# A change to a kernel

A Trainium2 kernel in raw Bass. Each change is traced through the code before it is run; then its result is given, and at the end why.

## The inputs

The reference program's inputs, by name, type and shape:

~~~text
x: float32 [3125, 128]
src: int32 [50000]
dst: int32 [50000]
edge_attr_64: float32 [50000, 64]
edge_type_6: int32 [50000]
L0_gnn_W1l: float32 [128, 128]
L0_gnn_b1: float32 [128]
L0_gnn_W1r: float32 [128, 128]
L0_gnn_W2l: float32 [128, 128]
L0_gnn_b2: float32 [128]
L0_gnn_W2r: float32 [128, 128]
L1_gnn_nw1: float32 [128, 128]
L1_gnn_nb1: float32 [128]
L1_gnn_nw2: float32 [128, 128]
L1_gnn_nb2: float32 [128]
L1_gnn_ew1: float32 [64, 128]
L1_gnn_eb1: float32 [128]
L1_gnn_ew2: float32 [128, 128]
L1_gnn_eb2: float32 [128]
L1_gnn_m0w1: float32 [384, 128]
L1_gnn_m0b1: float32 [128]
L1_gnn_m0w2: float32 [128, 128]
L1_gnn_m0b2: float32 [128]
L1_gnn_m1w1: float32 [384, 128]
L1_gnn_m1b1: float32 [128]
L1_gnn_m1w2: float32 [128, 128]
L1_gnn_m1b2: float32 [128]
L1_gnn_aw1: float32 [128, 128]
L1_gnn_ab1: float32 [128]
L1_gnn_aw2: float32 [128, 128]
L1_gnn_ab2: float32 [128]
L2_gnn_W_l: float32 [6, 128, 128]
L2_gnn_W_r: float32 [6, 128, 128]
L2_gnn_b: float32 [6, 128]
L2_gnn_emb: float32 [6, 128]
L2_gnn_gamma: float32 [128]
L2_gnn_beta: float32 [128]
L3_gnn_W: float32 [128, 128]
L3_gnn_b: float32 [128]
~~~

## The kernel

This version passes the check below. Parts that the changes do not touch are left out, as marked.

~~~python
from contextlib import ExitStack
import concourse.bass as bass
from concourse import mybir
from concourse.alu_op_type import AluOpType as ALU
F32 = mybir.dt.float32
I32 = mybir.dt.int32
ACT = mybir.ActivationFunctionType
AX_X = mybir.AxisListType.X
DVE_ENGINE = (mybir.EngineType.DVE,)
PE_ENGINE = (mybir.EngineType.PE,)
P = 128
N_NODES = 3125
N_EDGES = 50000
D = 128
D_EDGE = 64
TYPES = 6
EPS = 1e-5
NB = -(-N_NODES // P)
NPAD = NB * P
SORT_GROUPS = 7
SORT_BODY = 4 * SORT_GROUPS
EC = -(-N_EDGES // P // SORT_BODY) * SORT_BODY
SORT_ITERS = EC // SORT_BODY
EPAD = EC * P
NCH = -(-(N_EDGES + NB * (P - 1)) // P // 16) * 16
NS = NCH * P
BODY = 16
HALF = BODY // 2
PAIRS = BODY // 2
ITERS = NCH // BODY
# ... lines 31 to 36 stand in the diff
ACCW = D + TYPES
ARENA = 36800
GROUPS = -(-NB // 4)
assert NCH % BODY == 0 and NCH // 4 <= P
assert NCH * P >= N_EDGES + NB * (P - 1) - (P - 1)
WEIGHTS = [("w1l", D), ("w1r", D), ("w2l", D), ("w2r", D), ("nw1", D), ("nw2", D), ("aw1", D), ("aw2", D),
           ("ewa", D), ("ewb", D), ("ew2t", D), ("w3", D), ("m0w1", 3 * D), ("m0w2", D), ("m1w1", 3 * D), ("m1w2", D),
# ... lines 44 to 47 left out
def columns(parts):
    at, out = 0, {}
    for name, n in parts:
        out[name] = (at, at + n)
        at += n
    return out, at
# ... lines 54 to 56 left out
def gnn_kernel(nc, src, dst, etype, x, ea, wpack, rows, out):
    ctx = ExitStack()
    with ctx:
# ... lines 60 to 64 left out
        hb_dram = nc.dram_tensor("backward_messages", (2 * NS, HB), F32).ap()
# ... lines 66 to 69 left out
        blk_dram = nc.dram_tensor("chunk_blocks", (2, NCH), I32).ap()
# ... lines 71 to 81 left out
        iota128 = sb("iota128", [P, P])
# ... lines 83 to 95 left out
        blkrow = sb("block_of_chunk", [1, 2, NCH], I32)
# ... lines 97 to 107 left out
        gring = sb("gather_index_ring", [P, BODY], I32)
        pring = sb("scatter_index_ring", [P, BODY], I32)
        lane_row = sb("blank_slot_rows", [P, NCH])
# ... lines 111 to 128 left out
        ea_sb = take(SORT_BODY * D_EDGE).rearrange("p (g f) -> p g f", g=SORT_GROUPS)
# ... lines 130 to 132 left out
        hb_blank = take(HB)
        meta = onehot_b.rearrange("p b e -> p (b e)")[:, 0:NCH * FIELDS].rearrange("p (c r) -> p c r", r=FIELDS)
        top[0] = 0
        acc = take(NB * ACCW).rearrange("p (b f) -> p b f", b=NB)
        nodes = [take(NB * D).rearrange("p (b f) -> p b f", b=NB) for _ in range(4)]
        nA, nB, nC, nD = nodes
        gathered = take(PAIRS * 2 * 2 * D)
        gat_sb = gathered.rearrange("p (n k f) -> p n k f", n=PAIRS, k=2)
# ... lines 141 to 146 stand in the diff
        ot_sb = take(4 * 2 * P).rearrange("p (n f) -> p n f", n=4)
        pre = take(2 * 2 * (2 * D + 2)).rearrange("p (n k f) -> p n k f", n=2, k=2)
        hf_sb = take(2 * 2 * D).rearrange("p (n k f) -> p n k f", n=2, k=2)
        hb_sb = take(PAIRS * 2 * HB).rearrange("p (n k f) -> p n k f", n=PAIRS, k=2)
        e_sb = take(2 * HALF * D).rearrange("p (h c f) -> p h c f", h=2, f=D)
        hb_in = take(4 * 4 * HB).rearrange("p (q c r) -> p q c r", q=4, r=HB)
        c6 = take(2 * TYPES).rearrange("p (k t) -> p k t", k=2)
        def flat(node):
            return node.rearrange("p b f -> p (b f)")
        banks = [ctx.enter_context(nc.psum_tensor(f"bank{i}", [P, 512], F32)) for i in range(8)]
        tr_ps, pre_ps, sum_ps, back_ps = banks[0:2], banks[2:6], banks[6:8], banks[2:6]
# ... lines 158 to 171 left out
        ea_in = [sem(f"ea_in{g}") for g in range(SORT_GROUPS)]
        ea_turned = sem("ea_turned")
        ea_turned_out = sem("ea_turned_out")
        e_hid = sem("e_hid")
        e_hid_out = sem("e_hid_out")
        e_mm = sem("e_mm")
        rec_ready = sem("rec_ready")
# ... lines 179 to 190 left out
        counted = {"mm": 0, "act": 0, "dve": 0}
        class Stage:
            def __init__(self, groups, taker):
                self.groups, self.mm, self.out = groups, stage_mm, stage_out[taker]
                self.mm0, self.out0 = counted["mm"], counted[taker]
                counted["mm"] += groups
# ... lines 197 to 199 left out
        S = {name: Stage(groups, taker) for name, groups, taker in [
            ("xT", GROUPS, "act"), ("aggT", GROUPS, "act"), ("h1", GROUPS, "act"), ("h1T", GROUPS, "act"),
            ("agg2T", GROUPS, "act"), ("o0", GROUPS, "dve"), ("x1T", GROUPS, "act"), ("nh", GROUPS, "act"),
            ("emb", GROUPS, "act"),
            ("uw0", TABLE_GROUPS, "act"), ("accT0", GROUPS, "act"), ("new0", GROUPS, "dve"),
            ("ah0", GROUPS, "act"), ("emb0", GROUPS, "act"),
# ... lines 206 to 220 left out
        rec_out = [[sent_from[g]] for g in range(SORT_GROUPS - 1)] + [sent_from[SORT_GROUPS - 1:SORT_GROUPS + 1]]
        assert SORT_GROUPS + 1 == PAIRS
        def per_body(g):
            return 16 * 4 // len(rec_out[g])
        class Linear:
            def __init__(self, name, number, rows_dram, index, counts=False, weighted=False, stored=0):
# ... lines 227 to 231 left out
                self.gathered = gathered_into
                self.onehot = sem(name + "_onehot")
                self.mm = sem(name + "_mm")
                self.added = sem(name + "_added")
        class Message:
            def __init__(self, m, stored):
                self.m, self.stored = m, stored
                self.idx_ready, self.pos_ready = sem(f"m{m}_index_ready"), sem(f"m{m}_slots_ready")
                self.gathered, self.gathered0 = gathered_into, (2 + m) * PER_PASS
                self.sent = sent_from
                self.sent0 = [per_body(min(n, SORT_GROUPS - 1)) * SORT_ITERS + m * PER_PASS for n in range(PAIRS)]
                self.loaded = [sem(f"m{m}_loaded{h}") for h in range(2)]
                self.onehot = sem(f"m{m}_onehot")
                self.turned = sem(f"m{m}_turned")
                self.turned_out = sem(f"m{m}_turned_out")
                self.pre = sem(f"m{m}_pre")
                self.half = sem(f"m{m}_half_summed")
                self.summed = sem(f"m{m}_summed")
                self.relu = sem(f"m{m}_relu")
                self.mm = sem(f"m{m}_mm")
                self.added = sem(f"m{m}_added")
                self.c6 = sem(f"m{m}_c6")
                self.b_in = [sem(f"b{m}_in{q}") for q in range(4)]
                self.b_onehot = {who: sem(f"b{m}_onehot_{who}") for who in ("act", "pool", "dve")}
                self.b_squares = sem(f"b{m}_squares")
                self.b_mm = sem(f"b{m}_mm")
                self.b_added = sem(f"b{m}_added")
        HOT_BY = {"act": [0, 2, 4, 6], "pool": [1, 5], "dve": [3, 7]}
        def hot_count(who, i, n):
            return i * len(HOT_BY[who]) + (HOT_BY[who].index(n) + 1)
        pass_a = Linear("a", 0, x, srcidx, counts=True)
        pass_b = Linear("b", 1, h1_dram, srcidx, stored=16)
        layers = [Message(0, 48), Message(1, 80)]
        pass_c = Linear("c", 4, y_dram, yidx, weighted=True, stored=80)
        pass_d = Linear("d", 5, x3_dram, srcidx, stored=96)
# ... lines 267 to 277 stand in the diff
            sp.dma_start(key_i[:, 0, :], src).then_inc(keys_in, 16)
            sp.dma_start(key_i[:, 1, :], dst).then_inc(keys_in, 16)
            sp.dma_start(type_i, etype).then_inc(keys_in, 16)
            sp.dma_start(w_sb[:, :], wpack).then_inc(w_in, 16)
            sp.dma_start(r_sb[:, :], rows).then_inc(w_in, 16)
            for k, name in enumerate(SPREAD):
                a, b = R_AT[name]
                sp.dma_start(spread[:, k, :], rows[0:1, a:b].to_broadcast([P, D])).then_inc(w_in, 16)
            sp.wait_ge(blanks, 3)
            sp.dma_start(rec_by_lane, rec_blank.unsqueeze(1).to_broadcast([P, NCH, REC])).then_inc(blanks_out, 16)
# ... lines 288 to 291 left out
            for g in range(SORT_GROUPS):
                load_features(g, g * 4 * D_EDGE)
            sp.dma_start(hb_by_lane.rearrange("p (c r) -> p c r", r=HB),
                         hb_blank.unsqueeze(1).to_broadcast([P, NCH, HB])).then_inc(hb_blanks_out, 16)
            with sp.Fori(0, SORT_ITERS - 1) as i:
                for g in range(SORT_GROUPS):
                    sp.wait_ge(ea_turned, i * SORT_GROUPS + (g + 1))
                    load_features(g, (i + 1) * (SORT_BODY * D_EDGE) + g * 4 * D_EDGE)
            sp.wait_ge(map_ready, 2)
            for k in range(2):
                sp.dma_start(blk_dram[k].rearrange("(q c) -> q c", c=4),
                             ints[0:NCH // 4, k, 0:4]).then_inc(map_out, 16)
            sp.wait_ge(map_out, 32)
            sp.dma_start(blkrow[0:1, :, :], blk_dram.rearrange("(a k) c -> a k c", a=1)).then_inc(map_in, 16)
            for g in range(SORT_GROUPS):
                for sent in rec_out[g]:
                    sp.wait_ge(sent, per_body(g) * SORT_ITERS)
            for k in range(4):
                part = slice(k * NCH // 4, (k + 1) * NCH // 4)
# ... lines 311 to 316 left out
            for L in layers:
# ... lines 318 to 326 left out
                with sp.Fori(0, LASTI) as i:
                    for h in range(2):
                        sp.wait_ge(L.half, i * PAIRS + (4 * h + 4))
                        load_half(h, (i + 1) * BODY + h * HALF)
                for n in range(PAIRS):
                    sp.wait_ge(L.sent[n], L.sent0[n] + PER_PASS)
                def load_quad(q, col):
                    sp.dma_start(hb_in[:, q, :, :].rearrange("p c r -> p (c r)"),
                                 hb_by_lane[:, bass.ds(col, 4 * HB)]).then_inc(L.b_in[q], 16)
                for q in range(4):
# ... lines 337 to 343 stand in the diff
                sp.wait_ge(S["y"].out, S["y"].out0 + 2 * b + 2)
                sp.dma_start(y_v[:, b, :], y_ring[:, b % 8, :]).then_inc(y_out[b % 8], 16)
            sp.wait_ge(ready["hT"], 1)
            sp.dma_start(x3_dram.rearrange("(b p) f -> p b f", p=P), nA).then_inc(tables, 16)
            sp.wait_ge(out_done, 1)
            full = N_NODES // P
            sp.dma_start(out[0:full * P, :].rearrange("(b p) f -> p b f", p=P), nC[:, 0:full, :])\
# ... lines 351 to 354 left out
        def _(pool):
# ... lines 356 to 360 left out
            pool.iota(iota128[:, :], [[1, P]], base=0, channel_multiplier=0,
# ... lines 362 to 370 left out
            pool.iota(lane_row[:, :], [[1, NCH]], base=NS, channel_multiplier=NCH,
                      allow_small_or_imprecise_dtypes=True).then_inc(lane_rows, 1)
            pool.wait_ge(const_links, 4)
            pool.memset(rec_blank[:, EW + 1:EW + 2], -1.0).then_inc(blanks, 1)
            pool.memset(hb_blank[:, D:D + 1], -1.0).then_inc(blanks, 1)
            pool.affine_select(out=ident[:, :], in_=ident[:, :], compare_op=ALU.not_equal, fill=1.0,
                               base=0, pattern=[[-1, P]], channel_multiplier=1).then_inc(consts, 1)
            pool.affine_select(out=tri[:, :], in_=ones[:, :], compare_op=ALU.is_ge, fill=0.0,
                               base=-1, pattern=[[1, P]], channel_multiplier=-1).then_inc(consts, 1)
# ... lines 380 to 391 stand in the diff
                            out=rec_dram, out_offset=bass.IndirectOffsetOnAxis(ap=srow[:, e:e + 1], axis=0),
                            in_=staging[:, e, :], in_offset=None).then_inc(rec_out[g][e % len(rec_out[g])], 16)
            def gather(p, rows, n, wide):
                for k in range(2):
                    pool.indirect_dma_start(
                        out=gat_sb[:, n, k, 0:wide], out_offset=None, in_=rows,
                        in_offset=bass.IndirectOffsetOnAxis(ap=gring[:, 2 * n + k:2 * n + k + 1], axis=0))\
                        .then_inc(p.gathered[n], 16)
            def linear(p):
                if p.stored:
                    pool.wait_ge(tables, p.stored)
                def body(i, prev):
                    for n in range(PAIRS):
                        if n % 4 == 0:
# ... lines 406 to 412 stand in the diff
                with pool.Fori(0, LASTI) as j:
                    body(j + 1, j)
            def message(L):
                def send(n, i):
# ... lines 417 to 423 stand in the diff
                            out=hb_dram,
                            out_offset=bass.IndirectOffsetOnAxis(ap=pring[:, 2 * n + k:2 * n + k + 1], axis=0),
                            in_=hb_sb[:, n, k, :], in_offset=None).then_inc(L.sent[n], 16)
                def body(i, prev):
                    for n in range(PAIRS):
                        if n % 4 == 0:
# ... lines 430 to 436 stand in the diff
                            send(n - 3, i)
                        elif prev is not None:
                            send(n + 5, prev)
                pool.wait_ge(tables, L.stored)
                body(0, None)
                with pool.Fori(0, LASTI) as j:
                    body(j + 1, j)
# ... lines 444 to 458 stand in the diff
            linear(pass_b)
            for L in layers:
                message(L)
                onehots_by_source(L)
            for h in range(8):
                pool.wait_ge(y_out[h], 16 * len(range(h, NB, 8)))
# ... lines 465 to 467 left out
        def _(act):
            def evacuate(name, dst_t, func=ACT.Copy, bias=None):
                st = S[name]
                for g in range(GROUPS):
                    act.wait_ge(st.mm, st.mm0 + g + 1)
                    src_ps = banks[g % 4][:, 0:width(g)]
                    if bias is None:
                        act.activation(span(dst_t, g), src_ps, func).then_inc(st.out, 1)
                    else:
                        act.activation(span(dst_t, g), src_ps, func, bias=bias).then_inc(st.out, 1)
# ... lines 478 to 487 stand in the diff
                                              scale=-1.0, bias=hb_in[:, n // 2, 2 * (n % 2) + k, D:D + 1])
                    last.then_inc(L.b_squares, 1)
# ... lines 490 to 499 stand in the diff
                    for at in range(len(mine)):
                        squares(i, at)
                        if at:
                            relu_of(i, at - 1)
                    relu_of(i, len(mine) - 1)
            def norm(k):
# ... lines 506 to 510 left out
            act.wait_ge(consts, 8)
            act.wait_ge(w_in, 16 * (2 + len(SPREAD)))
            act.wait_ge(fold_mm, 1)
            for m in range(2):
                act.activation(wca[:, m, 0, :], W(f"m{m}w1", 2 * D, D), ACT.Copy)
                act.activation(wca[:, m, 1, :], W(f"m{m}w1", 0, D), ACT.Copy)
                act.activation(c_row[0:1, m, :], banks[1][0:1, 256 + m * D:256 + (m + 1) * D], ACT.Copy)
# ... lines 518 to 528 stand in the diff
                for g in range(SORT_GROUPS):
                    features_out(i, g)
                    hidden_out(i, g)
            evacuate("xT", nB)
            evacuate("aggT", nC)
            evacuate("h1", nD, ACT.Relu)
            evacuate("h1T", nB)
# ... lines 536 to 540 left out
            for L in layers:
                m = L.m
                st = S[f"uw{m}"]
                for g in range(st.groups):
                    n = min(2, NB - 2 * g)
                    act.wait_ge(st.mm, st.mm0 + g + 1)
                    act.activation(lt[:, 2 * g:2 * g + n, :].rearrange("p b f -> p (b f)"),
                                   banks[g % 4][:, 0:n * 2 * D], ACT.Copy).then_inc(st.out, 1)
                def turned_out(n, count):
                    act.wait_ge(L.turned, count + 1)
# ... lines 551 to 558 stand in the diff
                        .then_inc(L.relu, 1)
# ... lines 560 to 566 stand in the diff
                    relu(i, PAIRS - 1)
                onehots_by_source(L)
                evacuate(f"accT{m}", nB)
                evacuate(f"ah{m}", nB, ACT.Relu, W("ab1"))
                if m == 0:
                    evacuate("emb0", nD, ACT.Identity, W("ab2"))
            norm(1)
            evacuate("x2T", nB)
            st = S["y"]
            for b in range(NB):
                if b >= 8:
                    act.wait_ge(y_out[b % 8], 16 * (b // 8))
                for h, (lo, hi) in enumerate(((0, 4 * D), (4 * D, TYPES * D))):
                    act.wait_ge(st.mm, st.mm0 + 2 * b + h + 1)
# ... lines 581 to 589 left out
        def _(dve):
# ... lines 591 to 605 left out
            for key in range(2):
# ... lines 607 to 610 left out
                link(dve.tensor_tensor(hot, tmp_f[:, 0, :].unsqueeze(1).to_broadcast(shape),
                                       iota_b[:, :].unsqueeze(2).to_broadcast(shape), ALU.is_equal))
# ... lines 613 to 628 left out
                link(dve.tensor_tensor_scan(running.rearrange("p b e -> p (b e)"),
                                            ones[:, 0:1].to_broadcast(line),
# ... lines 631 to 639 left out
                link(dve.scalar_tensor_tensor(out=tmp_f[:, 0, :], in0=tmp_f[:, 1, :], scalar=float(NCH),
# ... lines 641 to 645 left out
                    dve.tensor_copy(rec_row, tmp_f[:, 0, :]).then_inc(ranked, 1)
                    dve.wait_ge(ranked, 1)
            def make_records(i, prev):
                for g in range(SORT_GROUPS):
                    if prev is not None:
                        for sent in rec_out[g]:
                            dve.wait_ge(sent, prev * per_body(g) + per_body(g))
# ... lines 653 to 659 stand in the diff
                    last.then_inc(rec_ready, 1)
            make_records(0, None)
            with dve.Fori(0, SORT_ITERS - 1) as j:
                make_records(j + 1, j)
            shape = [P, 4, NB - 1]
            cmp = running.rearrange("p b e -> p (b e)")[:, 0:4 * (NB - 1)].rearrange("p (c b) -> p c b", c=4)
            for key in range(2):
                link(dve.tensor_tensor(cmp, start[:, key, 1:NB].unsqueeze(1).to_broadcast(shape),
                                       chunk_no[:, :].unsqueeze(2).to_broadcast(shape), ALU.is_le))
# ... lines 669 to 678 left out
            mc_i = running.rearrange("p b e -> p (b e)")[:, 0:2 * NCH].bitcast(I32).rearrange("p (k c) -> p k c", k=2)
            mc_f = running.rearrange("p b e -> p (b e)")[:, 2 * NCH:5 * NCH].rearrange("p (k c) -> p k c", k=3)
# ... lines 681 to 683 left out
            dve.tensor_copy(dloc[:, 0:NCH], fields[:, 1, :])
            dve.tensor_copy(mc_f[:, 1, :], fields[:, 2, :])
            link(dve.tensor_copy(mc_f[:, 2, :], fields[:, 3, :]))
            every = slice(0, NCH)
# ... lines 688 to 690 left out
            link(dve.tensor_tensor(types1h[:, every, :], mc_f[:, 1, :].unsqueeze(2).to_broadcast([P, NCH, TYPES]),
                                   iota_t[:, :].unsqueeze(1).to_broadcast([P, NCH, TYPES]), ALU.is_equal))
# ... lines 693 to 697 left out
            link(dve.tensor_tensor(mc_f[:, 0, :], mc_f[:, 0, :], lane_row[:, :], ALU.mult))
            link(dve.tensor_tensor(mc_f[:, 2, :], mc_f[:, 2, :], mc_f[:, 0, :], ALU.add))
            dve.tensor_copy(posidx[:, every], mc_f[:, 2, :]).then_inc(sort_done, 1)
            dve.wait_ge(sort_done, 1)
            def clear(p):
                dve.memset(acc, 0.0).then_inc(acc_clear[p], 1)
                dve.wait_ge(acc_clear[p], 1)
# ... lines 705 to 715 stand in the diff
            def block_numbers(which, i):
                return nc.values_load_multi_w_load_instructions(
                    blkrow[0:1, which, bass.ds(i * BODY, BODY)], engines=DVE_ENGINE, min_val=0, max_val=NB - 1,
                    skip_runtime_bounds_check_because="a chunk's block is a count of at most NB - 1 blocks")[1]
            def linear(p):
                def hot(i, n):
                    for k in range(2):
                        col = i * BODY + (2 * n + k)
                        last = dve.tensor_scalar(onehot[:, n % 4, k, :], iota128[:, :], dloc[:, bass.ds(col, 1)],
                                                 cw[:, bass.ds(col, 1)] if p.weighted else None, ALU.is_equal,
# ... lines 726 to 732 stand in the diff
                clear(p)
                for h in range(2):
                    list_half(gring, p.index, h, h * HALF, p.idx_ready)
                hot(0, 0)
                with dve.Fori(0, ITERS) as i:
                    blks = block_numbers(1, i)
                    for n in range(PAIRS):
                        if n:
                            add(i, n - 1, blks)
                        if n == 4:
                            list_half(gring, p.index, 0, i * BODY + BODY, p.idx_ready)
# ... lines 744 to 750 stand in the diff
                        last = dve.tensor_scalar(onehot[:, n % 4, k, :], iota128[:, :],
                                                 dloc[:, bass.ds(i * BODY + (2 * n + k), 1)], None, ALU.is_equal)
                    last.then_inc(L.onehot, 1)
                def half_total(i, n):
# ... lines 755 to 761 stand in the diff
                                      gat_sb[:, n, :, :].rearrange("p k (d f) -> p k d f", d=2),
                                      e_sb[:, n // 4, c:c + 2, :].unsqueeze(2).to_broadcast([P, 2, 2, D]),
                                      ALU.add).then_inc(L.half, 1)
                def total(i, n):
                    dve.wait_ge(L.half, i * PAIRS + (n + 1))
                    dve.wait_ge(L.pre, i * PAIRS + (n + 1))
                    dve.tensor_tensor(pre[:, n % 2, :, 0:2 * D], pre[:, n % 2, :, 0:2 * D],
# ... lines 769 to 784 stand in the diff
                clear(L)
                for h in range(2):
                    list_half(gring, srcidx, h, h * HALF, L.idx_ready)
                list_half(pring, posidx, 0, 0, L.pos_ready)
                hot(0, 0)
                hot(0, 1)
                with dve.Fori(0, ITERS) as i:
                    blks = block_numbers(1, i)
                    half_total(i, 0)
                    for n in range(PAIRS):
# ... lines 795 to 800 left out
                        if n == 4:
                            list_half(gring, srcidx, 0, i * BODY + BODY, L.idx_ready)
                            for k in range(4, PAIRS):
                                dve.wait_ge(L.sent[k], i * 32 + L.sent0[k])
                            list_half(pring, posidx, 1, i * BODY + HALF, L.pos_ready)
                    add(i, PAIRS - 1, blks)
                    list_half(gring, srcidx, 1, i * BODY + (BODY + HALF), L.idx_ready)
# ... lines 808 to 823 stand in the diff
                with dve.Fori(0, ITERS) as i:
                    blks = block_numbers(0, i)
                    for n in range(PAIRS):
                        if n + 1 in HOT_BY["dve"]:
                            hot(i, n + 1)
# ... lines 829 to 835 stand in the diff
                link(dve.tensor_scalar(small[:, 0, :], small[:, 0, :], 1.0 / D, None, ALU.mult))
                dve.tensor_tensor(nD, nD, small[:, 0, :].unsqueeze(2).to_broadcast([P, NB, D]), ALU.subtract)\
                    .then_inc(norm_centred, 1)
                dve.wait_ge(norm_squared, k + 1)
                dve.tensor_reduce(small[:, 1, :], nE, AX_X, ALU.add).then_inc(norm_var, 1)
                dve.wait_ge(norm_std, k + 1)
                link(dve.reciprocal(small[:, 3, :], small[:, 2, :]))
                return dve.tensor_tensor(to, nD, small[:, 3, :].unsqueeze(2).to_broadcast([P, NB, D]), ALU.mult)
            def take_out(name, dst_t, add_t):
                st = S[name]
                for g in range(GROUPS):
                    dve.wait_ge(st.mm, st.mm0 + g + 1)
# ... lines 848 to 850 left out
            def over_features(t):
                return t.unsqueeze(2).to_broadcast([P, NB, D])
# ... lines 853 to 867 left out
            for L in layers:
# ... lines 869 to 871 left out
                link(dve.tensor_tensor(small[:, 4, :], indeg[:, :], acc[:, :, HB - 1], ALU.add))
                dve.tensor_tensor(nE, ident[:, :].unsqueeze(1).to_broadcast([P, NB, D]),
# ... lines 874 to 883 left out
            link(dve.tensor_tensor(nD, nD, spread[:, 2, :].unsqueeze(1).to_broadcast([P, NB, D]), ALU.mult))
            link(dve.tensor_tensor(nD, nD, spread[:, 3, :].unsqueeze(1).to_broadcast([P, NB, D]), ALU.add))
# ... lines 886 to 893 left out
        def _(pe):
            pe.wait_ge(consts, 8)
            pe.wait_ge(w_in, 16 * (2 + len(SPREAD)))
            for m in range(2):
# ... lines 898 to 901 left out
                last = pe.matmul(row, ones[0:1, 0:1], R(f"m{m}b1"), start=False, stop=True)
            last.then_inc(fold_mm, 1)
            for key in range(2):
                pe.wait_ge(rank_tot, key + 1)
                pe.matmul(banks[0][:, 0:NB], tri[:, :], small[:, 0, :], start=True, stop=True)
                pe.matmul(banks[0][:, 64:64 + NB], ones[:, :], small[:, 0, :], start=True, stop=True)\
                    .then_inc(rank_sum, 1)
            pe.wait_ge(ranked, 1)
# ... lines 910 to 929 stand in the diff
                                         hid_sb[:, g % 2, (2 * k + j) * P:(2 * k + j + 1) * P], we2[:, :],
                                         start=True, stop=True)
                last.then_inc(e_mm, 1)
            def sort_body(i, prev):
                for g in range(SORT_GROUPS):
                    features(i, g)
                    if g:
                        own_part(i, g - 1)
                    elif prev is not None:
                        own_part(prev, SORT_GROUPS - 1)
# ... lines 940 to 943 left out
            own_part(SORT_ITERS - 1, SORT_GROUPS - 1)
            def groups(name, emit):
                st = S[name]
                before = list(S).index(name) - 1
                if before >= 0:
                    last_stage = list(S.values())[before]
                    pe.wait_ge(last_stage.out, last_stage.end)
                for g in range(st.groups):
                    if g >= 4:
                        pe.wait_ge(st.out, st.out0 + g - 3)
                    emit(g, banks[g % 4]).then_inc(st.mm, 1)
            def turn(name, src_t):
                def emit(g, bank):
                    for j, b in enumerate(blocks_of(g)):
                        last = pe.transpose(bank[:, j * P:(j + 1) * P], src_t[:, b, 0:D], ident[:, :])
                    return last
# ... lines 960 to 963 left out
            def node_rows(name, parts, bias):
                def emit(g, bank):
                    for j, b in enumerate(blocks_of(g)):
                        o = bank[:, j * P:(j + 1) * P]
                        pe.matmul(o, ones[0:1, :], bias, start=True, stop=False)
                        for k, (in_t, weight) in enumerate(parts):
                            last = pe.matmul(o, in_t[:, b, :], weight, start=False, stop=k == len(parts) - 1)
                    return last
                groups(name, emit)
            def block_numbers(which, i):
                return nc.values_load_multi_w_load_instructions(
                    blkrow[0:1, which, bass.ds(i * BODY, BODY)], engines=PE_ENGINE, min_val=0, max_val=NB - 1,
                    skip_runtime_bounds_check_because="a chunk's block is a count of at most NB - 1 blocks")[1]
            def linear(p):
# ... lines 978 to 984 stand in the diff
                                pe.matmul(sum_ps[n % 2][:, k * 256 + D:k * 256 + ACCW], onehot[:, n % 4, k, :],
                                          types1h[:, bass.ds(i * BODY + (2 * n + k), 1), :]
                                          .rearrange("p a t -> p (a t)"), start=True, stop=True)
                            last = pe.matmul(sum_ps[n % 2][:, k * 256:k * 256 + D], onehot[:, n % 4, k, :],
                                             gat_sb[:, n, k, 0:D], start=True, stop=True)
                        last.then_inc(p.mm, 1)
            def message(L):
# ... lines 992 to 1004 stand in the diff
                                         lt[:, bass.ds(blks[2 * n + k], 1), :].rearrange("p a f -> p (a f)"),
# ... lines 1006 to 1017 stand in the diff
                                      start=True, stop=True)
                        last = pe.matmul(sum_ps[n % 2][:, k * D:(k + 1) * D], onehot[:, n % 4, k, :],
                                         hf_sb[:, n % 2, k, :], start=True, stop=True)
                    last.then_inc(L.mm, 1)
                turned(0, 0)
                with pe.Fori(0, ITERS) as i:
                    blks = block_numbers(1, i)
                    for n in range(PAIRS):
                        turned(n + 1, i * PAIRS + (n + 1))
                        local_part(i, n, blks)
                        if n:
# ... lines 1029 to 1042 stand in the diff
            turn("xT", nA)
            linear(pass_a)
            pe.wait_ge(ready["aggT"], 1)
            turn("aggT", acc)
            pe.wait_ge(S["aggT"].out, S["aggT"].end)
            node_rows("h1", [(nC, W("w1l")), (nB, W("w1r"))], R("b1"))
            pe.wait_ge(S["h1"].out, S["h1"].end)
# ... lines 1050 to 1062 left out
            for L in layers:
                m = L.m
                def emit(g, bank):
                    for j in range(min(2, NB - 2 * g)):
# ... lines 1067 to 1071 left out
                        last = pe.matmul(o[:, 0:D], nD[:, 2 * g + j, :], wca[:, m, 0, :], start=True, stop=True)
                    return last
# ... lines 1074 to 1154 left out
~~~

## The check

Each version is built for the chip and then run in the instruction-level simulator with its race detector on. The run must end, and the outputs must be finite and agree with the reference within bounds. A version can fail by a data race, a semaphore race, a deadlock, NaN or inf, wrong values, a read of memory that it has not written, or a refusal by the build. The simulator fills memory that was never written with NaN and refuses most reads of bytes that still belong to an earlier tile.

## Change 1, to the kernel above

~~~diff
--- before.py
+++ after.py
@@ -31,6 +31,7 @@
 LASTI = ITERS - 1
 NCHX = NCH + BODY
 FIELDS = 4
+START = BODY
 EW = 2 * D
 REC = EW + FIELDS
 HB = D + 2
@@ -141,6 +142,8 @@
         nE = gathered[:, 0:NB * D].rearrange("p (b f) -> p b f", b=NB)
         table = take(NB * 2 * D)
         lt = table.rearrange("p (b f) -> p b f", b=NB)
+        back_hot = gathered[:, 0:PAIRS * 2 * P].rearrange("p (n k f) -> p n k f", n=PAIRS, k=2)
+        back_sq = gathered[:, PAIRS * 2 * P:2 * PAIRS * 2 * P].rearrange("p (n f) -> p n f", n=PAIRS)
         acc_odd = table[:, 0:NB * HB].rearrange("p (b f) -> p b f", b=NB)
         y_ring = table[:, 0:8 * TYPES * D].rearrange("p (n f) -> p n f", n=8)
         onehot = take(4 * 2 * P).rearrange("p (n k f) -> p n k f", n=4, k=2)
@@ -267,11 +270,11 @@
         acc_clear = {p: sem(f"clear{k}") for k, p in enumerate([pass_a, pass_b, *layers, pass_c, pass_d])}
         norm_centred, norm_squared = sem("norm_centred"), sem("norm_squared")
         norm_var, norm_std = sem("norm_var"), sem("norm_std")
-        start_at_one = [ea_turned_out, e_hid_out, rec_ready, e_hid, e_mm]
+        counters = [ea_turned_out, e_hid_out, rec_ready, e_hid, e_mm]
         for p in [pass_a, pass_b, pass_c, pass_d]:
-            start_at_one += [p.added, p.mm]
+            counters += [p.added, p.mm]
         for L in layers:
-            start_at_one += [L.added, L.mm, L.c6, L.relu, L.summed, L.turned_out, L.b_added, L.b_mm, L.b_onehot["act"]]
+            counters += [L.added, L.mm, L.c6, L.relu, L.summed, L.turned_out, L.b_added, L.b_mm, *L.b_onehot.values()]
         block = ctx.enter_context(nc.Block())
         @block.sync
         def _(sp):
@@ -337,7 +340,7 @@
                     load_quad(q, q * 4 * HB)
                 with sp.Fori(0, LASTI) as i:
                     for q in range(4):
-                        sp.wait_ge(L.b_mm, 1 + i * PAIRS + 2 * q + 2)
+                        sp.wait_ge(L.b_mm, START + i * PAIRS + 2 * q + 2)
                         load_quad(q, (i + 1) * (BODY * HB) + q * 4 * HB)
             y_v = y_dram.rearrange("(b p t) f -> p b (t f)", p=P, t=TYPES)
             for b in range(NB):
@@ -380,12 +383,12 @@
             pool.memset(small[:, 7, :], 1.0).then_inc(blanks, 1)
             def passed():
                 pool.sem_inc(waits_passed, 1)
-            for counter in start_at_one:
-                pool.sem_inc(counter, 1)
+            for counter in counters:
+                pool.sem_inc(counter, START)
             pool.wait_ge(blanks_out, 16)
             with pool.Fori(0, SORT_ITERS) as i:
                 for g in range(SORT_GROUPS):
-                    pool.wait_ge(rec_ready, 1 + i * SORT_GROUPS + (g + 1))
+                    pool.wait_ge(rec_ready, START + i * SORT_GROUPS + (g + 1))
                     passed()
                     for e in range(4 * g, 4 * g + 4):
                         pool.indirect_dma_start(
@@ -406,7 +409,7 @@
                             pool.wait_ge(p.idx_ready, i * 2 + (n // 4 + 1))
                             passed()
                         if prev is not None:
-                            pool.wait_ge(p.mm, 1 + prev * PAIRS + (n + 1))
+                            pool.wait_ge(p.mm, START + prev * PAIRS + (n + 1))
                             passed()
                         gather(p, p.rows, n, D)
                 body(0, None)
@@ -417,7 +420,7 @@
                     if n % 4 == 0:
                         pool.wait_ge(L.pos_ready, i * 2 + (n // 4 + 1))
                         passed()
-                    pool.wait_ge(L.relu, 1 + i * PAIRS + (n + 1))
+                    pool.wait_ge(L.relu, START + i * PAIRS + (n + 1))
                     passed()
                     for k in range(2):
                         pool.indirect_dma_start(
@@ -430,7 +433,7 @@
                             pool.wait_ge(L.idx_ready, i * 2 + (n // 4 + 1))
                             passed()
                         if prev is not None:
-                            pool.wait_ge(L.summed, 1 + prev * PAIRS + (n + 1))
+                            pool.wait_ge(L.summed, START + prev * PAIRS + (n + 1))
                             passed()
                         gather(L, uw_dram[L.m], n, 2 * D)
                         if n >= 3:
@@ -444,15 +447,15 @@
                 for n in range(5, PAIRS):
                     send(n, LASTI)
             def onehots_by_source(L):
-                pool.wait_ge(L.mm, 1 + NCH // 2)
+                pool.wait_ge(L.mm, START + NCH // 2)
                 pool.wait_ge(L.onehot, NCH // 2 + 2)
                 with pool.Fori(0, ITERS) as i:
                     for n in HOT_BY["pool"]:
                         pool.wait_ge(L.b_in[n // 2], i * 16 + 16)
-                        pool.wait_ge(L.b_mm, 1 + i * PAIRS + max(n - 3, 0))
+                        pool.wait_ge(L.b_mm, START + i * PAIRS + (n - 7))
                         passed()
                         for k in range(2):
-                            last = pool.tensor_scalar(onehot[:, n % 4, k, :], iota128[:, :],
+                            last = pool.tensor_scalar(back_hot[:, n, k, :], iota128[:, :],
                                                       hb_in[:, n // 2, 2 * (n % 2) + k, D:D + 1], None, ALU.is_equal)
                         last.then_inc(L.b_onehot["pool"], 1)
             linear(pass_a)
@@ -478,10 +481,10 @@
             def onehots_by_source(L):
                 mine = HOT_BY["act"]
                 def scratch(at, k):
-                    return ot_sb[:, at % 4, k * P:(k + 1) * P]
+                    return back_sq[:, at, k * P:(k + 1) * P]
                 def squares(i, at):
                     n = mine[at]
-                    act.wait_ge(L.b_onehot["act"], 1 + i * len(mine) + max(at - 3, 0))
+                    act.wait_ge(L.b_onehot["act"], START + i * len(mine) + (at - 3))
                     act.wait_ge(L.b_in[n // 2], i * 16 + 16)
                     for k in range(2):
                         last = act.activation(scratch(at, k), iota128[:, :], ACT.Square,
@@ -490,10 +493,10 @@
                 def relu_of(i, at):
                     n = mine[at]
                     act.wait_ge(L.b_squares, i * len(mine) + (at + 1))
-                    act.wait_ge(L.b_mm, 1 + i * PAIRS + max(n - 3, 0))
-                    act.activation(onehot[:, n % 4, :, :].rearrange("p k f -> p (k f)"), ot_sb[:, at % 4, :],
+                    act.wait_ge(L.b_mm, START + i * PAIRS + (n - 7))
+                    act.activation(back_hot[:, n, :, :].rearrange("p k f -> p (k f)"), back_sq[:, at, :],
                                    ACT.Relu, scale=-1.0, bias=ones[:, 0:1]).then_inc(L.b_onehot["act"], 1)
-                act.wait_ge(L.mm, 1 + NCH // 2)
+                act.wait_ge(L.mm, START + NCH // 2)
                 act.wait_ge(L.onehot, NCH // 2 + 2)
                 act.wait_ge(L.turned, NCH // 2 + 1)
                 with act.Fori(0, ITERS) as i:
@@ -518,11 +521,11 @@
             act.activation(we2[:, :], banks[1][:, 0:EW], ACT.Copy).then_inc(folded, 1)
             def features_out(i, g):
                 act.wait_ge(ea_turned, i * SORT_GROUPS + (g + 1))
-                act.wait_ge(e_hid, 1 + i * SORT_GROUPS + max(g - 1, 0))
+                act.wait_ge(e_hid, START + i * SORT_GROUPS + (g - 1))
                 act.activation(ea_t[:, g % 2, :], banks[g % 2][:, 0:2 * P], ACT.Copy).then_inc(ea_turned_out, 1)
             def hidden_out(i, g):
-                act.wait_ge(e_hid, 1 + i * SORT_GROUPS + (g + 1))
-                act.wait_ge(e_mm, 1 + i * SORT_GROUPS + max(g - 1, 0))
+                act.wait_ge(e_hid, START + i * SORT_GROUPS + (g + 1))
+                act.wait_ge(e_mm, START + i * SORT_GROUPS + (g - 1))
                 act.activation(hid_sb[:, g % 2, :], banks[2 + g % 2][:, :], ACT.Relu, bias=W("eb1"))\
                     .then_inc(e_hid_out, 1)
             with act.Fori(0, SORT_ITERS) as i:
@@ -551,8 +554,8 @@
                     act.activation(ot_sb[:, n % 4, :], tr_ps[n % 2][:, 0:2 * P], ACT.Copy)\
                         .then_inc(L.turned_out, 1)
                 def relu(i, n):
-                    act.wait_ge(L.summed, 1 + i * PAIRS + (n + 1))
-                    act.wait_ge(L.mm, 1 + i * PAIRS + max(n - 1, 0))
+                    act.wait_ge(L.summed, START + i * PAIRS + (n + 1))
+                    act.wait_ge(L.mm, START + i * PAIRS + (n - 1))
                     act.wait_ge(L.sent[n], i * 32 + L.sent0[n])
                     act.activation(hf_sb[:, n % 2, :, :], pre[:, n % 2, :, 0:D], ACT.Relu)
                     act.activation(hb_sb[:, n, :, :], pre[:, n % 2, :, D:2 * D + 2], ACT.Relu)\
@@ -560,7 +563,7 @@
                 turned_out(0, 0)
                 with act.Fori(0, ITERS) as i:
                     for n in range(PAIRS):
-                        act.wait_ge(L.mm, 1 + i * PAIRS + max(n - 2, 0))
+                        act.wait_ge(L.mm, START + i * PAIRS + (n - 2))
                         turned_out(n + 1, i * PAIRS + (n + 1))
                         if n:
                             relu(i, n - 1)
@@ -653,7 +656,7 @@
                     dve.tensor_copy(srow[:, 4 * g:4 * g + 4], rec_row[:, bass.ds(i * SORT_BODY + 4 * g, 4)])
                     dve.tensor_copy(staging[:, 4 * g:4 * g + 4, EW:REC].rearrange("p e r -> p r e"),
                                     fld[:, :, bass.ds(i * SORT_BODY + 4 * g, 4)])
-                    dve.wait_ge(e_mm, 1 + i * SORT_GROUPS + (g + 1))
+                    dve.wait_ge(e_mm, START + i * SORT_GROUPS + (g + 1))
                     for k in range(2):
                         last = dve.tensor_copy(staging[:, 4 * g + k:4 * g + 4:2, 0:EW],
                                                banks[4 + 2 * (g % 2) + k][:, :].rearrange("p (e f) -> p e f", e=2))
@@ -705,11 +708,11 @@
             def list_half(ring, index, h, col, done):
                 dve.tensor_copy(ring[:, h * HALF:(h + 1) * HALF], index[:, bass.ds(col, HALF)]).then_inc(done, 1)
             def add_chunk(p_added, count, blk, part, ps):
-                dve.wait_ge(p_added, 1 + count)
+                dve.wait_ge(p_added, START + count)
                 slot = acc[:, bass.ds(blk, 1), 0:part].rearrange("p a f -> p (a f)")
                 dve.tensor_tensor(slot, slot, ps, ALU.add).then_inc(p_added, 1)
             def add_pair(p_added, count, blk0, blk1, part, ps0, ps1):
-                dve.wait_ge(p_added, 1 + count)
+                dve.wait_ge(p_added, START + count)
                 for sums, blk, ps in ((acc, blk0, ps0), (acc_odd, blk1, ps1)):
                     slot = sums[:, bass.ds(blk, 1), 0:part].rearrange("p a f -> p (a f)")
                     dve.tensor_tensor(slot, slot, ps, ALU.add).then_inc(p_added, 1)
@@ -726,7 +729,7 @@
                                                  *([ALU.mult] if p.weighted else []))
                     last.then_inc(p.onehot, 1)
                 def add(i, n, blks):
-                    dve.wait_ge(p.mm, 1 + i * PAIRS + (n + 1))
+                    dve.wait_ge(p.mm, START + i * PAIRS + (n + 1))
                     for k in range(2):
                         add_chunk(p.added, i * BODY + (2 * n + k), blks[2 * n + k], p.width,
                                   sum_ps[n % 2][:, k * 256:k * 256 + p.width])
@@ -744,7 +747,7 @@
                         hot(i, n + 1)
                     add(i, PAIRS - 1, blks)
                     list_half(gring, p.index, 1, i * BODY + (BODY + HALF), p.idx_ready)
-                dve.wait_ge(p.added, 1 + NCH)
+                dve.wait_ge(p.added, START + NCH)
             def message(L):
                 def hot(i, n):
                     for k in range(2):
@@ -755,7 +758,7 @@
                     if n % 4 == 0:
                         dve.wait_ge(L.loaded[n // 4], i * 16 + 16)
                     dve.wait_ge(L.gathered[n], i * 32 + (L.gathered0 + 32))
-                    dve.wait_ge(L.relu, 1 + i * PAIRS + max(n - 1, 0))
+                    dve.wait_ge(L.relu, START + i * PAIRS + (n - 1))
                     dve.tensor_copy(pre[:, n % 2, :, 2 * D], sloc[:, bass.ds(i * BODY + 2 * n, 2)])
                     c = 2 * (n % 4)
                     dve.tensor_tensor(pre[:, n % 2, :, 0:2 * D].rearrange("p k (d f) -> p k d f", d=2),
@@ -769,16 +772,16 @@
                                       pre_ps[n % 4][:, :].rearrange("p (k f) -> p k f", k=2),
                                       ALU.add).then_inc(L.summed, 1)
                 def add(i, n, blks):
-                    dve.wait_ge(L.mm, 1 + i * PAIRS + (n + 1))
+                    dve.wait_ge(L.mm, START + i * PAIRS + (n + 1))
                     if L.m == 0:
-                        dve.wait_ge(L.c6, 1 + i * BODY + 2 * n)
+                        dve.wait_ge(L.c6, START + i * BODY + 2 * n)
                         dve.tensor_tensor(c6, sum_ps[n % 2][:, 256:256 + 2 * TYPES].rearrange("p (k t) -> p k t", k=2),
                                           types1h[:, bass.ds(i * BODY + 2 * n, 2), :], ALU.mult).then_inc(L.c6, 1)
                     for k in range(2):
                         add_chunk(L.added, i * BODY + (2 * n + k), blks[2 * n + k], D,
                                   sum_ps[n % 2][:, k * D:(k + 1) * D])
                     if L.m == 0:
-                        dve.wait_ge(L.c6, 1 + i * BODY + (2 * n + 1))
+                        dve.wait_ge(L.c6, START + i * BODY + (2 * n + 1))
                         dve.tensor_reduce(cw[:, bass.ds(i * BODY + 2 * n, 2)], c6, AX_X, ALU.add).then_inc(L.c6, 1)
                 for n in range(2):
                     dve.memset(pre[:, n, :, 2 * D + 1], 1.0)
@@ -808,16 +811,16 @@
                     for k in range(4):
                         dve.wait_ge(L.sent[k], i * 32 + (L.sent0[k] + 32))
                     list_half(pring, posidx, 0, i * BODY + BODY, L.pos_ready)
-                dve.wait_ge(L.added, 1 + NCH)
+                dve.wait_ge(L.added, START + NCH)
             def backward(L):
                 def hot(i, n):
                     dve.wait_ge(L.b_in[n // 2], i * 16 + 16)
                     c = 2 * (n % 2)
-                    dve.tensor_tensor(onehot[:, n % 4, :, :], iota128[:, :].unsqueeze(1).to_broadcast([P, 2, P]),
+                    dve.tensor_tensor(back_hot[:, n, :, :], iota128[:, :].unsqueeze(1).to_broadcast([P, 2, P]),
                                       hb_in[:, n // 2, c:c + 2, D:D + 1].to_broadcast([P, 2, P]),
                                       ALU.is_equal).then_inc(L.b_onehot["dve"], 1)
                 def add(i, n, blks):
-                    dve.wait_ge(L.b_mm, 1 + i * PAIRS + (n + 1))
+                    dve.wait_ge(L.b_mm, START + i * PAIRS + (n + 1))
                     add_pair(L.b_added, i * BODY + 2 * n, blks[2 * n], blks[2 * n + 1], HB,
                              back_ps[n % 4][:, 0:HB], back_ps[n % 4][:, 256:256 + HB])
                 link(dve.memset(acc_odd, 0.0))
@@ -829,7 +832,7 @@
                         if n:
                             add(i, n - 1, blks)
                     add(i, PAIRS - 1, blks)
-                dve.wait_ge(L.b_added, 1 + NCH)
+                dve.wait_ge(L.b_added, START + NCH)
                 link(dve.tensor_tensor(acc[:, :, 0:HB], acc[:, :, 0:HB], acc_odd[:, :, 0:HB], ALU.add))
             def norm(k, to):
                 link(dve.tensor_reduce(small[:, 0, :], nD, AX_X, ALU.add))
@@ -910,20 +913,20 @@
             pe.wait_ge(folded, 1)
             def features(i, g):
                 pe.wait_ge(ea_in[g], i * 16 + 16)
-                pe.wait_ge(ea_turned_out, 1 + i * SORT_GROUPS + max(g - 1, 0))
+                pe.wait_ge(ea_turned_out, START + i * SORT_GROUPS + (g - 1))
                 for k in range(2):
                     last = pe.transpose(banks[g % 2][:, k * P:(k + 1) * P],
                                         ea_sb[:, g, k * 2 * D_EDGE:(k + 1) * 2 * D_EDGE], ident[:, :])
                 last.then_inc(ea_turned, 1)
             def hidden(i, g):
-                pe.wait_ge(ea_turned_out, 1 + i * SORT_GROUPS + (g + 1))
-                pe.wait_ge(e_hid_out, 1 + i * SORT_GROUPS + max(g - 1, 0))
+                pe.wait_ge(ea_turned_out, START + i * SORT_GROUPS + (g + 1))
+                pe.wait_ge(e_hid_out, START + i * SORT_GROUPS + (g - 1))
                 pe.matmul(banks[2 + g % 2][:, 0:2 * P], W("ewa"), ea_t[:, g % 2, :], start=True, stop=True)
                 pe.matmul(banks[2 + g % 2][:, 2 * P:4 * P], W("ewb"), ea_t[:, g % 2, :], start=True, stop=True)\
                     .then_inc(e_hid, 1)
             def own_part(i, g):
-                pe.wait_ge(e_hid_out, 1 + i * SORT_GROUPS + (g + 1))
-                pe.wait_ge(rec_ready, 1 + i * SORT_GROUPS + max(g - 1, 0))
+                pe.wait_ge(e_hid_out, START + i * SORT_GROUPS + (g + 1))
+                pe.wait_ge(rec_ready, START + i * SORT_GROUPS + (g - 1))
                 for k in range(2):
                     for j in range(2):
                         last = pe.matmul(banks[4 + 2 * (g % 2) + k][:, j * EW:(j + 1) * EW],
@@ -978,7 +981,7 @@
                 with pe.Fori(0, ITERS) as i:
                     for n in range(PAIRS):
                         pe.wait_ge(p.onehot, i * PAIRS + (n + 1))
-                        pe.wait_ge(p.added, 1 + i * BODY + 2 * max(n - 1, 0))
+                        pe.wait_ge(p.added, START + i * BODY + 2 * (n - 1))
                         pe.wait_ge(p.gathered[n], i * 32 + (p.gathered0 + 32))
                         for k in range(2):
                             if p.counts:
@@ -992,13 +995,13 @@
                 def turned(n, count):
                     pe.wait_ge(L.onehot, count + 1)
                     if n:
-                        pe.wait_ge(L.turned_out, 1 + count - 1)
+                        pe.wait_ge(L.turned_out, START + count - 1)
                     for k in range(2):
                         last = pe.transpose(tr_ps[n % 2][:, k * P:(k + 1) * P], onehot[:, n % 4, k, :], ident[:, :])
                     last.then_inc(L.turned, 1)
                 def local_part(i, n, blks):
-                    pe.wait_ge(L.turned_out, 1 + i * PAIRS + (n + 1))
-                    pe.wait_ge(L.summed, 1 + i * PAIRS + max(n - 3, 0))
+                    pe.wait_ge(L.turned_out, START + i * PAIRS + (n + 1))
+                    pe.wait_ge(L.summed, START + i * PAIRS + (n - 3))
                     for k in range(2):
                         last = pe.matmul(pre_ps[n % 4][:, k * 2 * D:(k + 1) * 2 * D],
                                          ot_sb[:, n % 4, k * P:(k + 1) * P],
@@ -1006,12 +1009,12 @@
                                          start=True, stop=True)
                     last.then_inc(L.pre, 1)
                 def sums(i, n, blks):
-                    pe.wait_ge(L.relu, 1 + i * PAIRS + (n + 1))
-                    pe.wait_ge(L.added, 1 + i * BODY + 2 * max(n - 1, 0))
+                    pe.wait_ge(L.relu, START + i * PAIRS + (n + 1))
+                    pe.wait_ge(L.added, START + i * BODY + 2 * (n - 1))
                     for k in range(2):
                         if L.m == 0:
                             if k == 0:
-                                pe.wait_ge(L.c6, 1 + i * BODY + 2 * max(n - 1, 0))
+                                pe.wait_ge(L.c6, START + i * BODY + 2 * (n - 1))
                             pe.matmul(sum_ps[n % 2][:, 256 + k * TYPES:256 + (k + 1) * TYPES],
                                       ot_sb[:, n % 4, k * P:(k + 1) * P],
                                       icnt[:, bass.ds(blks[2 * n + k], 1), :].rearrange("p a t -> p (a t)"),
@@ -1029,14 +1032,14 @@
                             sums(i, n - 1, blks)
                     sums(i, PAIRS - 1, blks)
             def backward(L):
-                pe.wait_ge(L.added, 1 + NCH)
+                pe.wait_ge(L.added, START + NCH)
                 with pe.Fori(0, ITERS) as i:
                     for n in range(PAIRS):
                         who = next(who for who in HOT_BY if n in HOT_BY[who])
-                        pe.wait_ge(L.b_onehot[who], (who == "act") + hot_count(who, i, n))
-                        pe.wait_ge(L.b_added, 1 + i * BODY + 2 * max(n - 3, 0))
+                        pe.wait_ge(L.b_onehot[who], START + hot_count(who, i, n))
+                        pe.wait_ge(L.b_added, START + i * BODY + 2 * (n - 3))
                         for k in range(2):
-                            last = pe.matmul(back_ps[n % 4][:, k * 256:k * 256 + HB], onehot[:, n % 4, k, :],
+                            last = pe.matmul(back_ps[n % 4][:, k * 256:k * 256 + HB], back_hot[:, n, k, :],
                                              hb_in[:, n // 2, 2 * (n % 2) + k, :], start=True, stop=True)
                         last.then_inc(L.b_mm, 1)
             pe.wait_ge(x_in, 16)
~~~

### Trace

1. Hunks in order.
- Constants: `START = BODY` is 16.
- Views: `back_hot` takes floats 0..2047 of `gathered`, and `back_sq` takes floats 2048..4095.
- Counter list: renamed, and the pool and dve `b_onehot` semaphores join it.
- SP: the `load_quad` wait base on `b_mm`.
- Pool: `sem_inc(counter, START)`; bases on `rec_ready`, `p.mm`, `L.relu`, `L.summed`; `onehots_by_source` writes `back_hot` and waits `n - 7`.
- ACT: squares go to `back_sq`, relu to `back_hot`; the waits in `features_out`, `hidden_out`, `relu` and the `turned_out` loop lose `max(...,0)`.
- DVE: bases on `e_mm`, `added`, `mm`, `relu`, `c6`, `b_mm`, `b_added`; `hot` in backward writes `back_hot`.
- PE: `features`, `hidden`, `own_part`, `linear`, `local_part`, `sums`, `backward` lose `max`; `backward` reads `back_hot`.

2. Sizes. PAIRS = 8, so PAIRS*2*P = 2048 floats. `gathered` holds 8*2*2*128 = 4096 floats, so both views fit exactly. The view of `back_sq` is [P, 8, 256]; only `at` 0..3 is used, and `k*P:(k+1)*P` stays within 256. The operands remain SBUF for Pool, so PSUM is not touched by it.

3. First trips of the new waits. The smallest offset is n - 7 = -7, giving 9. `2 * (n - 3)` gives 10. `n - 1` gives 15. All are positive and are met by the single increment of 16. Could an engine increment before Pool's? `ea_turned_out` is raised by ACT only after `e_hid` >= 15, and Pool raises `ea_turned_out` earlier in its list. `e_mm` is raised by PE after `e_hid_out` >= 17, which ACT raises after `e_mm` >= 15. `b_onehot["dve"]` is raised long after gathers that Pool issued behind all the `sem_inc` lines. No early increment is found.

4. Is `gathered` free when backward starts? ACT and Pool wait `L.mm` >= 16 + 208 (NCH = 416). The last `L.mm` follows `relu`, then `summed`, then `half`, and that half followed the wait on `L.gathered[n]` and the read of `gat_sb`. DVE did those reads itself. The next layer's gathers wait on `tables`, stored after later node stages. The `nE` write comes after `dve.wait_ge(L.b_added, START + NCH)`, which needs every backward matmul. The aliases are ordered.

5. Reuse of `back_hot` slot n at trip i needs matmul (i-1, n): START + (i-1)*8 + n + 1 = START + i*8 + n - 7, exactly the wait. For i=3, n=5 that is 38, against 16+2*8+6 = 38. `back_sq`: START + (i-1)*4 + at + 1 = START + i*4 + at - 3, also exact. DVE's slots 3 and 7 have no direct wait, but `add(i-1, 7)` waited for all of trip i-1's `b_mm` first. These reuses are covered.

6. PE backward takes START + hot_count. For n=1, i=0, Pool: 17, one real one-hot. `back_ps[n % 4]` needs the adds of pair G-4, which is 2*(G-3): `2 * (n - 3)` matches. Eight pairs divide by four, so slots continue across the trip.

7. Linear and message passes: `sum_ps[n % 2]` at pair G needs the adds of G-2, namely 2*(G-1) of them; `2 * (n - 1)` matches because 8 is even. `pre_ps[n % 4]` with n - 3 and `pre[:, n % 2]` with n - 1 match likewise. `hf_sb[n % 2]` waits `L.mm` at n - 1, right again. `ot_sb[n % 4]` for n+1 needs matmul G-3, which is count n - 2, right. `c6` is one buffer, but its writes are gated by DVE's own exact count; PE's wait there concerns the sum bank.

8. The sorting loop has SORT_GROUPS = 7, an odd number, and rings indexed `g % 2`. Group (i-1, 6) uses slot 0, and so does (i, 0). Two neighbouring groups share a slot at each trip boundary. The old `max(g - 1, 0)` at g = 0 demanded i*7, all previous groups. The new form demands i*7 - 1, which stops at (i-1, 5). Does another wait supply the missing group? Each of the five places needs its own answer.

9. `features(i, 0)` writes banks[0], evacuated for (i-1, 6) by `features_out`. `hidden(i-1, 6)` waits `ea_turned_out` >= START + (i-1)*7 + 7 = START + i*7. The call of `hidden` stands in the left-out lines 940 to 943, presumably at the end of each g. With it there, this place is covered.

10. `features_out(i, 0)` writes `ea_t` slot 0, read by `hidden(i-1, 6)`. ACT's own earlier `hidden_out(i-1, 6)` waited `e_hid` >= START + i*7. Covered.

11. `hidden(i, 0)` writes banks[2]. `own_part(prev, SORT_GROUPS - 1)` comes in the branch before the left-out lines and waits `e_hid_out` >= START + i*7. `hidden_out(i, 0)` overwrites `hid_sb` slot 0, read by `own_part(i-1, 6)`; it waits `e_hid` for `hidden(i, 0)`, issued behind that own part. The Trainium skill's page on TensorE says matmuls complete in program order, so this read is over.

12. `own_part(i, 0)` writes `banks[4 + 2 * (g % 2) + k]`, that is banks 4 and 5, as `own_part(i-1, 6)` did. DVE must have copied them for (i-1, 6), which raises `rec_ready` to START + i*7. With i = 1 the required value is 23; the new wait asks `START + 7 + (0 - 1)` = 22, met after group (0, 5).

13. Can the rest of PE's chain imply DVE's copy of (0, 6)? `features(1, 0)` and `features(1, 1)` wait `ea_in` (SP, gated by `ea_turned`) and `ea_turned_out` (ACT). `hidden` waits ACT's semaphores, and `own_part(1, 0)` waits `e_hid_out` >= 24, also ACT. ACT waits only `ea_turned`, `e_hid` and `e_mm`, all PE's. `own_part(0, 6)` waits `rec_ready` >= 16 + 5 = 21. Nothing printed brings in DVE's seventh record.

14. DVE's side: `make_records` for (0, 6) waits `e_mm` >= 23, then copies banks 4 and 5 to `staging`. PE meanwhile may pass 22 and run `start=True` matmuls into the same banks. The read and the write are unordered, in the same bank and quadrants. The Trainium skill's PSUM page calls a TensorE write beside a VectorE read of one bank a collision. In later trips DVE also waits on the scatters in `rec_out`, which widens the gap. For i = 2 the wait is 29 where 30 is needed, so the hole recurs at every boundary.

15. Weighing. The backward aliasing and the even rings hold up. The fault is the odd group count against the two-slot PSUM ring in `own_part`, met at the second sorting trip, before any message pass. The missing ordering exists on every schedule, so a race detector should report it; wrong edge records would be only a possible later effect. The forecast is a data race on banks 4 and 5.

Verdict before the run: it fails with a data race (chance of passing: 4 in 100).

### Result

The version failed with a data race.

~~~text
PsumBankConflict: PSUM bank conflict (core 0): PE WRITE(bank4) and the earlier DVE READ(bank4) both use PSUM bank 4, partitions 0-31, and nothing orders them: the earlier instruction is DVE instruction #83 and engine PE is only synchronized with DVE instructions through #80.
Prior Instruction I-2915 : DVE TensorCopy wait:S[e_mm]>=23 out=[dt.float32@arena_set+31378:[[36800, 128], [520, 2], [1, 256]]] in=[dt.float32@bank4_set:[[512, 128], [1, 512]]] 
Current Instruction I-6418 :  PE Matmult wait:S[rec_ready]>=R[PE_tmp_6387] out=[dt.float32@bank4_set:[[512, 128], [1, 256]]] in=[dt.float32@edge_to_hidden_set:[[256, 128], [1, 256]], dt.float32@arena_set+34722:[[36800, 128], [1, 128]]] start_tensor_calc=True stop_tensor_calc=True tile_size=(128, 128) tile_position=(0, 0) 
  Fil
~~~

## Trying a fix

Steps 12 to 14 found it: matmul I-6418 is `own_part(1, 0)`, whose wait needs only 22. DVE read I-2915, after `e_mm` 23, is group (0, 6)'s copy of bank4. Steps 9 to 11 cover the other four waits, `features` likely through left-out lines.

~~~diff
--- before.py
+++ after.py
@@ -927,5 +927,5 @@
             def own_part(i, g):
                 pe.wait_ge(e_hid_out, START + i * SORT_GROUPS + (g + 1))
-                pe.wait_ge(rec_ready, START + i * SORT_GROUPS + (g - 1))
+                pe.wait_ge(rec_ready, START + i * SORT_GROUPS + max(g - 1, 0))
                 for k in range(2):
                     for j in range(2):
~~~

At i = 1, g = 0 the wait becomes 23, which includes DVE's copy of (0, 6). That copy needs only `own_part(0, 6)`, already issued, so no cycle arises, and the first trip asks 16, met by Pool. The other four weakened waits had already run at this boundary before the report. The main risk is a fault in the later, unreached passes, such as the aliases in `gathered`; their counts recount correctly, so passing is likely. Chance of passing: 88 in 100.

The patched version passed the check.

The pass confirms that the missing seventh record was the fault. It covers the whole kernel: the `gathered` aliases, the even rings and the other four weakened waits ran together, none of them alone; it was not run on a chip. The patch cures the fault and adds no more order than the bank reuse needs. It gives up the clamp-free form in one wait. That `features`, `hidden` and `hidden_out` are covered rests on where `hidden` is called, which is in the left-out lines.

## Why change 1 failed

The rule of reuse comes from the code: with 7 groups a trip and two slots, the first group of a trip must wait for every group of earlier trips, the last one included. Before the change `max(g - 1, 0)` supplied that at g = 0. The PSUM page makes a TensorE write beside a VectorE read of one bank and quadrant a hardware collision with wrong data, so a chip can give wrong records when DVE lags.

The trace in hindsight. Step 12 decided it, and step 13 checked that PE's other waits, on ACT and SP, do not bring in the missing record. Recounted: 24 for `e_hid_out`, 21 for `own_part(0, 6)`, 29 against 30 at i = 2, and 38 in step 5 all hold. Step 9 rested on the left-out call of `hidden` ("presumably at the end of each g"), and step 11 rests on the same call, since it needs `hidden(i, 0)` to come behind `own_part(i-1, 6)`. The patched version keeps the base of 16, the backward aliases, the even-ring waits and the other four sorting waits as the change wrote them, so its pass supports steps 3 to 7 and 9 to 11.

To carry over. When a clamp such as `max(g - 1, 0)` is dropped from a looped wait, check that the group count per trip is a multiple of the ring depth. If it is not, count the wait at each group of trip 1 where the clamp took effect against the last user of its slot. Where the count falls short, look for another wait that brings that user in.
